# A change to a kernel

A Trainium2 kernel in raw Bass. Each change is traced through the code before it is run; then its result is given, and at the end why.

## The inputs

From the reference program:

~~~python
kernel_name = 'mk_recurrent_d2_jaxref_r8_4c1522'
~~~

The reference program's inputs, by name, type and shape:

~~~text
L0_attn_x: float32 [8, 512, 256]
L0_attn_Wq: float32 [256, 256]
L0_attn_Wk: float32 [64, 256]
L0_attn_Wv: float32 [64, 256]
L0_attn_Wo: float32 [256, 256]
L0_ffn_W1: float32 [1024, 256]
L0_ffn_W2: float32 [256, 1024]
L0_ffn_W3: float32 [1024, 256]
L1_attn_Wq: float32 [256, 256]
L1_attn_Wk: float32 [256, 256]
L1_attn_Wv: float32 [256, 256]
L1_attn_Wo: float32 [256, 256]
L1_attn_lambda_q1: float32 [8]
L1_attn_lambda_k1: float32 [8]
L1_attn_lambda_q2: float32 [8]
L1_attn_lambda_k2: float32 [8]
L1_attn_subln_weight: float32 [16]
L1_ffn_gate_w: float32 [8, 256]
L1_ffn_gate_bias: float32 [8]
L1_ffn_shared_gw: float32 [704, 256]
L1_ffn_shared_dw: float32 [256, 352]
L1_ffn_up_w: float32 [8, 352, 256]
L1_ffn_down_w: float32 [8, 256, 176]
~~~

## The kernel

This version passes the check below. Parts that the changes do not touch are left out, as marked.

~~~python
import math
from contextlib import ExitStack
import concourse.bass as bass
from concourse import mybir
F32 = mybir.dt.float32
F32R = mybir.dt.float32r
BF16 = mybir.dt.bfloat16
I32 = mybir.dt.int32
ALU = mybir.AluOpType
ACT = mybir.ActivationFunctionType
AX = mybir.AxisListType
P = 128
T = 512
NT = T // P
C = 256
KC = C // P
B = 8
G4 = 4
UNITS = (4, 8)
U0 = (0, UNITS[0])
U_ALL = sum(UNITS)
DH = (16, 8)
DV = 16
# ... lines 24 to 26 left out
HT = (8, 14)
J_ALL = sum(HT)
SHARED_T = 3
NE = 8
EH = 176
EPS = 1e-5
LAMBDA_INIT = 0.8 - 0.6 * math.exp(-0.3 * 12)
BIG = 3.0e38
QK_MAX = 1.0e18
RSQRT_MAGIC = 1597463007.0
MROW = P - 1
PACKS = 11
SCORE_PACKS = [(0, g, 1) for g in range(4)] + [(1, g, 1) for g in range(4)] + [(2, 0, 2), (2, 2, 2), (3, 0, 4)]
# ... lines 40 to 47 stand in the diff
PROJ = [
    [(True, 0, 128, 0), (False, 256, 64, 0), (True, 128, 128, 8)],
# ... lines 50 to 55 stand in the diff
    return u in (UNITS[0] - 1, U_ALL - 1)
def layer_tile(j):
    return (0, j) if j < HT[0] else (1, j - HT[0])
def gate_segments(n):
    r, out = P * n, []
    while r < P * n + P:
        e = r // EH
        m = min(EH * (e + 1), P * n + P) - r
        out.append((e, r - P * n, m))
        r += m
    return out
def gated_layers_kernel(nc, x_in, w0_qk, w0_v, w0_o, w_up, w0_down, w1_qk, w1_v, w1_o, w1_down,
                        w1_gate, gate_bias, lambdas, subln, c_ident, c_hadamard, c_dist, c_causal, out):
    with ExitStack() as ctx:
        def sb(name, shape, dt=F32):
            return ctx.enter_context(nc.sbuf_tensor(name, shape, dt))
        def sem(name):
            s = ctx.enter_context(nc.semaphore(name))
            body_sems.append(s)
            return s
        body_sems = []
        dram = lambda name, shape: nc.dram_tensor(name, shape, F32, kind="Internal").ap()
        q_img = [dram(f"q_img{l}", [UNITS[l] * G4, ROWS[l], T]) for l in (0, 1)]
        k_img = [dram("k_img0", [4, ROWS[0], T]), dram("k_img1", [32, ROWS[1], T])]
        gate_img = dram("gate_img", [NE, T])
        up_img = dram("up_img", [J_ALL, P, 2 * T])
        wqk = [sb("wqk0", [P, 2, KC, 320], F32R), sb("wqk1", [P, 2, KC, 512], F32R)]
        wv = [sb("wv0", [P, 2, KC, 64], F32R), sb("wv1", [P, 2, KC, 256], F32R)]
        wgate = sb("wgate", [P, 2, KC, NE], F32R)
        wo = [sb("wo0", [P, KC, C]), sb("wo1", [P, KC, C])]
        wdown = [sb("wdown0", [P, HT[0], C]), sb("wdown1", [P, HT[1], C])]
        bias_e = sb("bias_e", [P, NE])
# ... lines 88 to 93 left out
        dist = sb("dist", [P, T])
        minus_half = sb("minus_half", [P, 4])
        qring = [sb("qring0", [P, 2, G4, T], F32R), sb("qring1", [P, 2, G4, T], F32R)]
        kring = [sb("kring0", [P, 2, T], F32R), sb("kring1", [P, 2, T], F32R)]
        upring = sb("upring", [P, UP_SLOTS, 2, 2, KC, P], F32R)
        gring = sb("gring", [P, 2, T])
        hbuf = sb("hbuf", [P, HT[1], T])
        probs = sb("probs", [P, 2, G4, T])
        slots = probs[:].rearrange("p a g n -> p (a g) n")
        xin = sb("xin", [P, NT, C])
        x = sb("x", [P, NT, C])
        xn = [sb("xn0", [P, NT, C]), sb("xn1", [P, NT, C])]
        xnT = [sb("xnT0", [P, 2, KC, T], F32R), sb("xnT1", [P, 2, KC, T], F32R)]
        v = [sb("v0", [P, NT, NV[0], DV + 1]), sb("v1", [P, NT, NV[1], DV + 1])]
        shared8 = sb("shared8", [P, 2048])
        estrip = shared8[:].rearrange("p (g n) -> p g n", g=G4)
        on = shared8[:].rearrange("p (t h d) -> p t h d", t=NT, h=32)
        o_sb = xn
        oT = slots[:, 6:8, :]
        ot = sb("ot", [P, T])
        tb = sb("tb", [P, T])
        fo = sb("fo", [P, NT, C])
        stats = sb("stats", [P, NT, 6])
        mv = sb("mv", [P, NT, 2])
        rstd = sb("rstd", [P, NT])
        rden = sb("rden", [P, 16])
        nmax = sb("nmax", [P, 2, NT, G4])
        mneg = sb("mneg", [G4, T], F32R)
        rt = sb("rt", [P, 6, NT, NE])
        rs = sb("rs", [P, NT])
        gT = sb("gT", [NE, T])
        nw = sb("nw", [P, 4, 64])
        bank = [ctx.enter_context(nc.psum_tensor(f"bank{i}", [P, 512], F32)) for i in range(8)]
        MX, SC, PV, MISC, FB = bank[0:2], bank[2:4], bank[4], bank[5], bank[6:8]
# ... lines 128 to 146 left out
        tmp8 = hbuf[:, 8:12, :].rearrange("p a n -> p (a n)").rearrange("p (t n) -> p t n", t=HT[0])
# ... lines 148 to 155 left out
        with nc.Block() as block:
# ... lines 157 to 192 left out
            def _(dve):
# ... lines 194 to 199 left out
                for b in (1, 2, 4):
                    for i in range(0, HT[0], 2 * b):
# ... lines 202 to 209 left out
                for i, (stage, w, _) in enumerate(raw):
# ... lines 211 to 222 left out
                nc.vector.memset(rt[:].rearrange("p a t e -> p (a t e)"), BIG)
# ... lines 224 to 226 left out
                for i in (0, 1):
                    nc.vector.tensor_tensor(lam_in[:, 2 * i, :], lam_in[:, 2 * i, :], lam_in[:, 2 * i + 1, :],
                                            ALU.mult).then_inc(s_lam, 1)
# ... lines 230 to 235 left out
                nc.vector.tensor_scalar(gln[:], gln[:], 1.0 - LAMBDA_INIT, None, ALU.mult)
            @block.scalar
            def _(act):
# ... lines 239 to 245 left out
                for t in range(HT[0]):
# ... lines 247 to 251 left out
            def _(pe):
                pe.wait_ge(s_fw, 14)
                pe.wait_ge(s_small, 96)
                for t in range(HT[0]):
                    if t >= 4:
                        pe.wait_ge(s_hade, t - 3)
                    nc.tensor.matmul(bank[t % 4][:, 0:C], hadamard, tmp8[:, t, :], start=True, stop=True).then_inc(s_had, 1)
                pe.wait_ge(s_zero, 1)
                nc.tensor.matmul(PV[:], zero_t[:, 0, 0:P], zero_t[:, 0, :], start=True, stop=True)
        with nc.Block() as block:
            @block.sync
            def _(sp):
                for s in (0, 1):
                    sp.dma_start(kring[0][MROW:MROW + 1, s, :].bitcast(F32), ones_row[0:1, :]).then_inc(s_kones, 16)
                sp.wait_ge(s_kones, 32)
        nc.gpsimd.dma_reset()
        nc.all_engine_barrier()
        for s in body_sems:
            nc.sync.sem_clear(s)
        body_sems.clear()
        two = lambda name: [sem(f"{name}_{l}") for l in (0, 1)]
        s_x = sem("x_loaded")
        s_stat, s_aggr, s_veps, s_rstd = two("stats_ready"), two("moments_ready"), two("var_plus_eps"), two("rstd_ready")
        s_xn, s_xnTp, s_xnhi, s_xnlo = two("xn_ready"), two("xnT_in_psum"), two("xnT_high_ready"), two("xnT_low_ready")
        s_proj, s_pc = two("projection_in_psum"), two("projection_copied")
        s_phi, s_plo = two("projection_high_ready"), two("projection_low_ready")
        s_img = [[sem(f"image_written_{l}_{i}") for i in range(len(PROJ[l]))] for l in (0, 1)]
        s_vp, s_v = two("v_in_psum"), two("v_ready")
        s_rp = sem("router_logits_in_psum")
        s_rtk = sem("router_steps")
        s_rsg = sem("router_tanh_ready")
        s_rT = sem("router_weights_transposed")
        s_rTc = sem("router_weights_copied")
        s_rimg = sem("router_weights_written")
        s_mp, s_mr, s_mT = two("max_scores_in_psum"), two("max_reduced"), two("max_transposed")
        s_mc, s_mrow = two("max_copied"), two("max_row_loaded")
        s_ring = {u: sem(f"ring_of_unit_{u}_loaded") for u in (0, 1)}
        s_ringn = [sem("ring_even_loaded"), sem("ring_odd_loaded")]
        s_sc = sem("scores_in_psum")
# ... lines 291 to 296 stand in the diff
        s_rd = sem("denominators_inverted")
        s_on = sem("outputs_normalised")
        s_up = [sem(f"up_weights_loaded_{i}") for i in range(UP_SLOTS)]
        s_uppre = sem("next_up_weights_loaded")
        s_gr = [sem("expert_weights_loaded_even"), sem("expert_weights_loaded_odd")]
        s_g = sem("gate_half_in_psum")
        s_u = sem("linear_half_in_psum")
        s_t = sem("tanh_ready")
        s_gu = sem("gate_half_used")
        s_h = sem("hidden_ready")
        s_hw = sem("hidden_weighted")
        s_dn = sem("down_in_psum")
        s_fo = sem("ffn_silu_ready")
# ... lines 310 to 325 left out
        def write_images(sp, l, tiles):
            for i in tiles:
# ... lines 328 to 332 left out
                for t, part in enumerate((0, 0, 1) if is_q else (0, 1, 0)):
                    sp.dma_start(img[:, d * t:d * t + d, :], stage(i, part)[0:m, :]).then_inc(s_img[l][i], 16)
        def ring_load(sp, u):
            l = layer_of(u)
            w = u - U0[l]
# ... lines 338 to 351 left out
        def wait_ring(eng, u):
            if u == 0:
                eng.wait_ge(s_ring[0], 32)
            elif u >= 2:
                eng.wait_ge(s_ringn[u % 2], 16 * sum(2 if layer_of(i) == 0 else 5 for i in range(2 + u % 2, u + 1, 2)))
        def max_row(sp, u):
            k, n = mx(u)
            sp.wait_ge(s_mc[k], n + 1)
            sp.dma_start(qring[layer_of(u)][MROW:MROW + 1, u % 2, :, :].bitcast(F32),
                         mneg[:].bitcast(F32)).then_inc(s_mrow[k], 16)
        def up_load(sp, j, done=None):
            if j >= UP_SLOTS:
# ... lines 364 to 372 stand in the diff
        def pe_turn(pe, l, half):
            pe.wait_ge(s_xn[l], half + 1)
            if half:
                pe.wait_ge(s_xnlo[l], KC)
            for k in range(KC):
                for tt in (2 * half, 2 * half + 1):
                    last = nc.tensor.transpose(MX[k][:, tt * P:(tt + 1) * P], xn[l][:, tt, k * P:(k + 1) * P], ident[:])
            last.then_inc(s_xnTp[l], 1)
        def pe_project(pe, l, i):
# ... lines 382 to 385 left out
            product(bk[0:m, :], wqk[l], xnT[l], lambda w, p, k: w[:, p, k, c0:c0 + m],
                    lambda t, p, k: t[:, p, k, :]).then_inc(s_proj[l], 1)
        def pe_v(pe, l):
# ... lines 389 to 391 left out
            for tt in range(NT):
                o = MX[1][:, tt * w:(tt + 1) * w] if l == 0 else (PV, MISC)[tt // 2][:, (tt % 2) * w:(tt % 2 + 1) * w]
                last = product(o, xnT[l], wv[l], lambda t, p, k: t[:, p, k, tt * P:(tt + 1) * P],
                               lambda w_, p, k: w_[:, p, k, :])
            last.then_inc(s_vp[l], 1)
        def pe_max_pack(pe, u, i):
            l, s = layer_of(u), u % 2
            k, before = mx(u)
            n = PACKS * before + i
# ... lines 401 to 411 left out
        def pe_max_turn(pe, u):
            k, n = mx(u)
            pe.wait_ge(s_mr[k], PACKS * (n + 1))
            for qt in range(NT):
                last = nc.tensor.transpose(MISC[0:G4, qt * P:(qt + 1) * P], nmax[:, u % 2, qt, :], ident[:])
            last.then_inc(s_mT[k], 1)
        def pe_score_pack(pe, u, i):
            l, s = layer_of(u), u % 2
            n = PACKS * u + i
            kt, g0, heads = SCORE_PACKS[i]
            w = T - P * kt
            if n >= 2:
                pe.wait_ge(s_exp, n - 1)
            if i == 0 and u:
                pe.wait_ge(s_mrow[1], 16 * u)
            for g in range(g0, g0 + heads):
                last = nc.tensor.matmul(SC[n % 2][:, (g - g0) * w:(g - g0 + 1) * w],
                                        kring[l][:, s, kt * P:(kt + 1) * P],
                                        qring[l][:, s, g, kt * P:T], start=True, stop=True)
            last.then_inc(s_sc, 1)
# ... lines 432 to 437 stand in the diff
                hv = u if l == 0 else 2 * (u - U0[1]) + g // 2
                last = nc.tensor.matmul(PV[32 * g:32 * g + DV + 1, kt * P:T], v[l][:, kt, hv, :],
                                        probs[:, kt % 2, g, 0:T - P * kt], start=(kt == 0),
                                        stop=(kt == NT - 1), skip_group_check=True)
            last.then_inc(s_pv, 1)
        def pe_out_turn(pe, u):
            pe.wait_ge(s_ot, u + 1)
            if not last_of_layer(u):
                pe.wait_ge(s_mc[1], u + 1)
            else:
                pe.wait_ge(s_on, u)
# ... lines 449 to 464 stand in the diff
                pe.wait_ge(s_h, (HT[0], J_ALL)[l])
                if l == 1:
                    pe.wait_ge(s_hw, HT[1] - SHARED_T)
            for j in js:
                last = nc.tensor.matmul(FB[tt // 2][:, (tt % 2) * C:(tt % 2 + 1) * C], hbuf[:, j, tt * P:(tt + 1) * P],
                                        wdown[l][:, j, :], start=(j == 0), stop=(j == HT[l] - 1))
            if tt % 2 and js[-1] == HT[l] - 1:
                last.then_inc(s_dn, 1)
        def pe_o_turn(pe, l):
            pe.wait_ge(s_on, (UNITS[0], U_ALL)[l])
            if l == 1:
                pe.wait_ge(s_rm, RMS_STEPS)
            for k in range(KC):
                for tt in range(NT):
                    last = nc.tensor.transpose((PV, MISC)[k][:, tt * P:(tt + 1) * P], o_sb[l][:, tt, k * P:(k + 1) * P],
                                               ident[:])
                last.then_inc(s_oTt, 1)
        def pe_attention_out(pe, l, half):
            pe.wait_ge(s_oTs, 2 * (l + 1))
            for tt in (2 * half, 2 * half + 1):
                for k in range(KC):
                    last = nc.tensor.matmul(SC[half][:, (tt % 2) * C:(tt % 2 + 1) * C], oT[:, k, tt * P:(tt + 1) * P],
                                            wo[l][:, k, :], start=(k == 0), stop=(k == KC - 1))
            last.then_inc(s_so, 1)
        def act_turn(act, l, half):
            for k in range(KC):
                act.wait_ge(s_xnTp[l], half + 1)
                nc.scalar.copy(xnT[l][:, 0, k, half * 256:half * 256 + 256],
# ... lines 493 to 497 left out
        def act_v(act, l):
            act.wait_ge(s_vp[l], 1)
            if l == 0:
                last = nc.scalar.copy(v[0][:, :, :, 0:DV], MX[1][:, 0:256].rearrange("p (t h d) -> p t h d", t=NT, h=4))
            else:
                for i in range(2):
                    last = nc.scalar.copy(v[1][:, 2 * i:2 * i + 2, :, 0:DV],
                                          (PV, MISC)[i][:].rearrange("p (t h d) -> p t h d", t=2, h=16))
            last.then_inc(s_v[l], 1)
        def act_strips(act, u):
            for g in range(G4):
                last = nc.scalar.activation(estrip[:, g, :], dist[:], ACT.Exp, scale=-SLOPES[4 * u + g])
                if u:
                    last.then_inc(s_es, 1)
# ... lines 512 to 517 left out
        def act_exps(act, u, i):
            n = PACKS * u + i
            kt, g0, heads = SCORE_PACKS[i]
            w = T - P * kt
            act.wait_ge(s_sc, n + 1)
            if 4 * u + kt >= 2:
                act.wait_ge(s_pv, 4 * u + kt - 1)
            if u == U0[1] and i == 0:
                wait_images(act, 1, 4)
            nc.scalar.activation(probs[:, kt % 2, g0:g0 + heads, 0:w],
                                 SC[n % 2][:, 0:heads * w].rearrange("p (g n) -> p g n", g=heads),
                                 ACT.Exp, scale=EXP_SCALE[layer_of(u)]).then_inc(s_exp, 1)
        def act_tanh(act, j):
            act.wait_ge(s_g, j + 1)
            if j:
                act.wait_ge(s_gu, j)
            if j == HT[0]:
                act.wait_ge(s_fo, 2)
            nc.scalar.activation(tb[:], FB[0][:], ACT.Tanh, scale=0.5).then_inc(s_t, 1)
        def act_tanh_down(act, l, half):
            act.wait_ge(s_dn, 2 * l + half + 1)
            act.wait_ge(s_gu, (HT[0], J_ALL)[l])
            if half:
                act.wait_ge(s_fo, 2 * l + half)
            nc.scalar.activation(tb[:], FB[half][:], ACT.Tanh, scale=0.5).then_inc(s_t, 1)
        def act_pv_copy(act, u):
            act.wait_ge(s_pv, 4 * (u + 1))
            if u:
                act.wait_ge(s_oTp, u)
            nc.scalar.copy(ot[:], PV[:]).then_inc(s_ot, 1)
        def act_o_turn(act, l):
            for k in range(KC):
                act.wait_ge(s_oTt, 2 * l + k + 1)
                nc.scalar.copy(oT[:, k, :], (PV, MISC)[k][:]).then_inc(s_oTs, 1)
        def dve_norm(dve, l, half):
# ... lines 553 to 559 left out
            for tt in (2 * half, 2 * half + 1):
                last = nc.vector.tensor_scalar(xn[l][:, tt, :], src[:, tt, :], mv[:, tt, 0:1], rstd[:, tt:tt + 1],
                                               ALU.subtract, ALU.mult)
            last.then_inc(s_xn[l], 1)
# ... lines 564 to 569 left out
        def dve_turn(dve, l, half):
            for k in range(KC):
                dve.wait_ge(s_xnhi[l], 2 * half + k + 1)
                cols = slice(half * 256, half * 256 + 256)
                nc.vector.tensor_tensor(xnT[l][:, 1, k, cols], MX[k][:, cols], xnT[l][:, 0, k, cols].bitcast(F32),
# ... lines 575 to 589 left out
        def dve_maxima(dve, u, i):
# ... lines 591 to 593 left out
            n = PACKS * before + i
            dve.wait_ge(s_mp[k], n + 1)
            if i == 0 and before >= 2:
                dve.wait_ge(s_mT[1], before - 1)
            nc.vector.tensor_reduce(nmax[:, u % 2, qt, g0:g0 + heads],
                                    MX[n % 2][:, 0:heads * w].rearrange("p (g n) -> p g n", g=heads),
                                    AX.X, ALU.max, negate=True).then_inc(s_mr[k], 1)
        def dve_distances(dve, u, kt):
            w = T - P * kt
# ... lines 603 to 610 stand in the diff
                                           ALU.mult).then_inc(s_gu, 1)
        def dve_linear_half(dve, j):
            dve.wait_ge(s_u, j + 1)
            dve.wait_ge(s_gu, j + 1)
            h = hbuf[:, layer_tile(j)[1], :]
            nc.vector.scalar_tensor_tensor(h, h, 0.5, FB[1][:], ALU.mult, ALU.mult).then_inc(s_h, 1)
        def dve_down_half(dve, l, half):
            dve.wait_ge(s_t, (HT[0], J_ALL + 2)[l] + half + 1)
            nc.vector.scalar_tensor_tensor(fo[:, 2 * half:2 * half + 2, :].rearrange("p t c -> p (t c)"), tb[:], 1.0,
                                           FB[half][:], ALU.add, ALU.mult).then_inc(s_fo, 1)
        def dve_normalise(dve, u):
            l = layer_of(u)
            dve.wait_ge(s_oTp, u + 1)
            m = MISC[:].rearrange("p (a c) -> p a c", c=32)
            if u:
                dve.wait_ge(s_on, u)
            nc.vector.reciprocal(rden[:], m[:, :, DV]).then_inc(s_rd, 1)
            dve.wait_ge(s_rd, u + 1)
            if l == 0:
                o = o_sb[0][:, :, 64 * u:64 * u + 64].rearrange("p t (g d) -> p t g d", g=G4)
            else:
                w = u - U0[1]
                o = on[:, :, 4 * w:4 * w + 4, :]
            nc.vector.tensor_tensor(
                o, MISC[:].rearrange("p (t g c) -> p t g c", t=NT, g=G4)[:, :, :, 0:DV],
                rden[:].rearrange("p (t g) -> p t g", t=NT).unsqueeze(3).to_broadcast([P, NT, G4, DV]),
                ALU.mult).then_inc(s_on, 1)
        def dve_router(dve):
            sc, scb, top, two_, w, rep = (rt[:, i] for i in range(6))
            dve.wait_ge(s_rsg, 1)
            nc.vector.tensor_scalar(sc, sc, 1.0, 0.5, ALU.add, ALU.mult).then_inc(s_rtk, 1)
            dve.wait_ge(s_rtk, 1)
            nc.vector.tensor_tensor(scb, sc, bias_e[:].unsqueeze(1).to_broadcast([P, NT, NE]), ALU.add).then_inc(s_rtk, 1)
            dve.wait_ge(s_rtk, 2)
            for tt in range(NT):
                last = nc.vector.max(top[:, tt, :], scb[:, tt, :])
            last.then_inc(s_rtk, 1)
# ... lines 648 to 650 left out
            for tt in range(NT):
                last = nc.vector.match_replace(rep[:, tt, :], two_[:, tt, :], scb[:, tt, :], -BIG)
            last.then_inc(s_rtk, 1)
            dve.wait_ge(s_rtk, 5)
            nc.vector.scalar_tensor_tensor(w, rep, -BIG, sc, ALU.is_equal, ALU.mult).then_inc(s_rtk, 1)
# ... lines 656 to 660 left out
            nc.vector.tensor_tensor(w, w, rs[:].unsqueeze(2).to_broadcast([P, NT, NE]), ALU.mult).then_inc(s_rtk, 1)
        def dve_rms(dve):
# ... lines 663 to 672 left out
            dve.wait_ge(s_on, U_ALL)
            step(nc.vector.scalar_tensor_tensor(o3, pair[:, :, 1, :], lam[:, 5:6], pair[:, :, 0, :], ALU.mult, ALU.add))
            dve.wait_ge(s_xnTp[0], 2)
            step(nc.vector.tensor_tensor(sq, o3, o3, ALU.mult))
            step(nc.vector.tensor_reduce(ms, sq, AX.X, ALU.add))
            step(nc.vector.tensor_scalar(ms, ms, 1.0 / DV, EPS, ALU.mult, ALU.add))
            step(nc.vector.tensor_scalar(sh.bitcast(I32), ms.bitcast(I32), 1, None, ALU.arith_shift_right))
            step(nc.vector.tensor_scalar(y.bitcast(I32), sh.bitcast(I32), -1.0, RSQRT_MAGIC, ALU.mult, ALU.add))
            for _ in range(3):
                step(nc.vector.tensor_tensor(a, y, y, ALU.mult))
                step(nc.vector.scalar_tensor_tensor(a, a, -0.5, ms, ALU.mult, ALU.mult))
                step(nc.vector.scalar_tensor_tensor(y, a, 1.5, y, ALU.add, ALU.mult))
            step(nc.vector.tensor_tensor(o3, o3, y.unsqueeze(2).to_broadcast([P, 64, DV]), ALU.mult))
            nc.vector.tensor_tensor(o3, o3, gln[:].unsqueeze(1).to_broadcast([P, 64, DV]), ALU.mult).then_inc(s_rm, 1)
            assert n + 1 == RMS_STEPS
        def dve_update_x(dve, l, half):
            dve.wait_ge(s_so, 2 * l + half + 1)
            dve.wait_ge(s_fo, 2 * l + half + 1)
            tts = slice(2 * half, 2 * half + 2)
            f = fo[:, tts, :].rearrange("p t c -> p (t c)")
            nc.vector.scalar_tensor_tensor(f, SC[half][:], 0.5, f, ALU.mult, ALU.mult).then_inc(s_gx, 1)
# ... lines 694 to 696 left out
        with nc.Block() as block:
            @block.sync
            def _(sp):
                load_x(sp, slice(0, T))
                for j in range(UP_SLOTS):
# ... lines 702 to 708 left out
                sp.wait_ge(s_uppre, 16 * UP_SLOTS)
                sp.wait_ge(s_mrow[0], 16)
            @block.tensor
            def _(pe):
                for half in (0, 1):
                    pe_turn(pe, 0, half)
                pe.wait_ge(s_xnlo[0], 2 * KC)
# ... lines 716 to 720 left out
                for i in range(PACKS):
# ... lines 722 to 724 left out
            def _(act):
# ... lines 726 to 730 left out
                act_strips(act, 0)
                act_max_copy(act, 0)
            @block.vector
            def _(dve):
# ... lines 735 to 738 left out
                    dve_turn(dve, 0, half)
                for i in range(3):
                    dve_project(dve, 0, i)
                for i in range(PACKS):
                    dve_maxima(dve, 0, i)
            @block.gpsimd
            def _(pool):
                for half in (0, 1):
                    pool_norm(pool, 0, half)
                for i in range(3):
                    pool_project(pool, 0, i)
        nc.all_engine_barrier()
        for s in body_sems:
            nc.sync.sem_clear(s)
        nc.all_engine_barrier()
        with nc.Fori(0, B) as b:
            with nc.Block() as block:
                @block.sync
                def _(sp):
                    def rest_of_unit(u):
                        for j in (TILE_IN.get(u), TILE_AFTER.get(u)):
                            if j is not None and UP_SLOTS <= j + 2 < J_ALL:
                                up_load(sp, j + 2)
                        if not last_of_layer(u) and not last_of_layer(u + 1):
                            sp.wait_ge(s_sc, PACKS * (u + 1))
                            ring_load(sp, u + 2)
                        if not last_of_layer(u):
                            max_row(sp, u + 1)
                    for u in range(UNITS[0]):
# ... lines 768 to 770 left out
                    ring_load(sp, UNITS[0])
                    ring_load(sp, UNITS[0] + 1)
# ... lines 773 to 775 left out
                    max_row(sp, UNITS[0])
                    up_load(sp, FRONT_TILES[-1] + 2)
                    load_x(sp, bass.ds((b + 1) * T, T))
                    for u in range(UNITS[0], U_ALL):
                        rest_of_unit(u)
                    sp.wait_ge(s_u, J_ALL)
                    for j in range(UP_SLOTS):
                        sp.dma_start(upring[:, j].rearrange("p a h k n -> p (a h k n)").bitcast(F32), up_img[j])\
# ... lines 784 to 789 left out
                    sp.dma_start(out[bass.ts(b, T), :].rearrange("(t p) c -> p t c", p=P), x[:]).then_inc(s_out, 16)
                    wait_images(sp, 0, 3)
                    sp.wait_ge(s_ring[1], 32)
                    sp.wait_ge(s_uppre, 16 * UP_SLOTS)
                    sp.wait_ge(s_mrow[0], 16)
                    sp.wait_ge(s_out, 16)
                @block.tensor
                def _(pe):
                    def unit(u):
                        more = not last_of_layer(u)
                        if more:
                            wait_ring(pe, u + 1)
                        for i in range(PACKS):
# ... lines 803 to 825 stand in the diff
                    pe_down(pe, 0, 0)
                    pe_down(pe, 0, 1)
                    pe_o_turn(pe, 0)
                    pe_attention_out(pe, 0, 0)
                    pe_down(pe, 0, 2)
                    pe_down(pe, 0, 3)
                    pe_turn(pe, 1, 0)
                    pe_attention_out(pe, 0, 1)
                    pe_turn(pe, 1, 1)
                    pe.wait_ge(s_xnlo[1], 2 * KC)
# ... lines 836 to 841 left out
                    for tt in range(NT):
                        last = product(MISC[:, tt * NE:(tt + 1) * NE], xnT[1], wgate,
                                       lambda t, p, k: t[:, p, k, tt * P:(tt + 1) * P], lambda w, p, k: w[:, p, k, :])
                    last.then_inc(s_rp, 1)
                    for j in FRONT_TILES[:2]:
                        pe_up(pe, j, 0)
                        pe_up(pe, j, 1)
                    pe.wait_ge(s_rtk, 9)
                    for tt in range(NT):
                        last = nc.tensor.transpose(MISC[0:NE, tt * P:(tt + 1) * P], rt[:, 4, tt, :], ident[:])
                    last.then_inc(s_rT, 1)
                    pe.wait_ge(s_pc[1], 4)
                    wait_ring(pe, UNITS[0])
                    for i in range(PACKS):
                        pe_max_pack(pe, UNITS[0], i)
                        if i in (2, 4):
                            pe_up(pe, FRONT_TILES[2], (2, 4).index(i))
                        if i in (6, 8):
                            pe_up(pe, FRONT_TILES[3], (6, 8).index(i))
                    pe.wait_ge(s_rTc, 1)
                    pe_max_turn(pe, UNITS[0])
                    pe_up(pe, FRONT_TILES[4], 0)
                    pe_up(pe, FRONT_TILES[4], 1)
                    for u in range(UNITS[0], U_ALL):
                        unit(u)
                    pe.wait_ge(s_xnlo[0], 2 * KC)
# ... lines 868 to 870 left out
                    pe_out_turn(pe, U_ALL - 1)
# ... lines 872 to 875 left out
                    work = [(tt, j) for tt in (2, 3) for j in range(HT[1])]
                    done = 0
                    for i in range(PACKS):
                        pe_max_pack(pe, 0, i)
                        upto = len(work) * (i + 1) // PACKS
                        for tt, j in work[done:upto]:
                            pe_down(pe, 1, tt, [j])
                        done = upto
                    pe_o_turn(pe, 1)
                    pe_attention_out(pe, 1, 0)
                    pe_attention_out(pe, 1, 1)
                    pe_max_turn(pe, 0)
                @block.scalar
                def _(act):
# ... lines 890 to 907 stand in the diff
                    act_o_turn(act, 0)
                    act_tanh_down(act, 0, 1)
                    act_turn(act, 1, 0)
                    act_turn(act, 1, 1)
                    act_project(act, 1, 0)
                    act_project(act, 1, 1)
                    act_v(act, 1)
                    act_project(act, 1, 2)
                    act_project(act, 1, 3)
                    act.wait_ge(s_rp, 1)
                    nc.scalar.activation(rt[:, 0].rearrange("p t e -> p (t e)"), MISC[:, 0:NT * NE], ACT.Tanh,
                                         scale=0.5).then_inc(s_rsg, 1)
                    for j in FRONT_TILES[:2]:
                        act_tanh(act, j)
                    act.wait_ge(s_rT, 1)
                    nc.scalar.copy(gT[:], MISC[0:NE, :]).then_inc(s_rTc, 1)
                    for j in FRONT_TILES[2:4]:
                        act_tanh(act, j)
                    act_max_copy(act, UNITS[0])
                    act_tanh(act, FRONT_TILES[4])
                    for u in range(UNITS[0], U_ALL):
# ... lines 929 to 933 left out
                    act_strips(act, 0)
                    act_tanh_down(act, 1, 0)
                    act_tanh_down(act, 1, 1)
                    act_o_turn(act, 1)
                    act.wait_ge(s_mrow[1], 16 * (U_ALL - 1))
                    act_max_copy(act, 0)
                @block.vector
                def _(dve):
                    def unit(u):
                        more = not last_of_layer(u)
# ... lines 944 to 962 stand in the diff
                    dve_update_x(dve, 0, 0)
                    dve_norm(dve, 1, 0)
                    dve_down_half(dve, 0, 1)
                    dve_turn(dve, 1, 0)
                    dve_update_x(dve, 0, 1)
                    dve_norm(dve, 1, 1)
                    dve_turn(dve, 1, 1)
                    for i in range(4):
                        dve_project(dve, 1, i)
                    dve_gate_half(dve, FRONT_TILES[0])
                    dve_linear_half(dve, FRONT_TILES[0])
                    dve_router(dve)
                    dve_gate_half(dve, FRONT_TILES[1])
                    dve_linear_half(dve, FRONT_TILES[1])
                    for i in range(PACKS):
                        dve_maxima(dve, UNITS[0], i)
                        if i == 4:
                            dve_gate_half(dve, FRONT_TILES[2])
                        if i == 6:
                            dve_linear_half(dve, FRONT_TILES[2])
                        if i == 8:
                            dve_gate_half(dve, FRONT_TILES[3])
                    dve_linear_half(dve, FRONT_TILES[3])
                    dve_gate_half(dve, FRONT_TILES[4])
# ... lines 987 to 997 stand in the diff
                    dve_rms(dve)
                    dve_down_half(dve, 1, 0)
                    dve.wait_ge(s_mT[1], U_ALL - 2)
                    for i in range(PACKS):
                        dve_maxima(dve, 0, i)
                    dve_down_half(dve, 1, 1)
                    dve_update_x(dve, 1, 0)
                    dve_update_x(dve, 1, 1)
                def weigh(pool, j):
                    n = j - HT[0] - SHARED_T
                    if n < 0:
                        return
                    pool.wait_ge(s_h, j + 1)
                    pool.wait_ge(s_gr[n % 2], 16 * sum(len(gate_segments(m)) for m in range(n % 2, n + 1, 2)))
                    h = hbuf[:, j - HT[0], :]
                    nc.gpsimd.tensor_tensor(h, h, gring[:, n % 2, :], ALU.mult).then_inc(s_hw, 1)
                def gate_load(pool, j):
                    n = j - HT[0] - SHARED_T
                    if n < 0 or j >= J_ALL:
                        return
                    if n >= 2:
                        pool.wait_ge(s_hw, n - 1)
                    for e, r, m in gate_segments(n):
                        nc.gpsimd.dma_start(gring[r:r + m, n % 2, :],
# ... lines 1022 to 1027 stand in the diff
                        pool_project(pool, 1, i)
                    pool.wait_ge(s_rTc, 1)
                    nc.gpsimd.dma_start(gate_img, gT[:]).then_inc(s_rimg, 16)
                    pool.wait_ge(s_rimg, 16)
                    first = HT[0] + SHARED_T
                    gate_load(pool, first)
                    gate_load(pool, first + 1)
                    for j in FRONT_TILES:
                        if j >= first:
                            weigh(pool, j)
                            gate_load(pool, j + 2)
                    for u in range(UNITS[0], U_ALL):
                        if u == U_ALL - 1:
                            for half in (0, 1):
                                pool_norm(pool, 0, half)
                        for kt in range(NT):
                            pool.wait_ge(s_exp, PACKS * u + PACKS_TO[kt])
                            pr = probs[:, kt % 2, :, 0:P]
                            nc.gpsimd.affine_select(pr, pr, [[0, G4], [1, P]], ALU.is_ge, 0.0, base=0,
                                                    channel_multiplier=-1).then_inc(s_pm, 1)
                            if kt == 0 and u - 1 in TILE_AFTER and u > UNITS[0]:
                                weigh(pool, TILE_AFTER[u - 1])
                                gate_load(pool, TILE_AFTER[u - 1] + 2)
                        if u in TILE_IN:
                            weigh(pool, TILE_IN[u])
                            gate_load(pool, TILE_IN[u] + 2)
                    for i in range(3):
# ... lines 1055 to 1062 stand in the diff
    import concourse.bacc as bacc
    from concourse.bass_utils import run_bass_kernel_spmd
    a = {k: np.asarray(v) for k, v in inputs.items()}
    def chunks(w):
        return np.ascontiguousarray(w.T.reshape(KC, P, -1).transpose(1, 0, 2))
    def up_tiles(gate, lin):
        both = np.stack([gate, lin]).reshape(2, -1, P, KC, P)
        return both.transpose(1, 4, 0, 3, 2).reshape(-1, P, 2 * KC * P)
    def down_tiles(w):
        return np.ascontiguousarray(w.T.reshape(-1, P, C).transpose(1, 0, 2))
# ... lines 1073 to 1077 left out
    down1 = np.concatenate([a["L1_ffn_shared_dw"], pad.T, dn.transpose(1, 0, 2).reshape(C, -1)], axis=1)
# ... lines 1079 to 1081 left out
    d = np.arange(T)[None, :] - np.arange(P)[:, None]
    dist = np.where(d >= 0, np.sqrt(np.maximum(d, 0)), 1.0e30).astype(np.float32)
    causal = np.where(np.arange(P)[None, :] <= np.arange(P)[:, None], 0.0, -BIG).astype(np.float32)
# ... lines 1085 to 1108 left out
    out = nc.dram_tensor("out", (B * T, C), F32, kind="ExternalOutput").ap()
    gated_layers_kernel(nc, *args, out)
    r = run_bass_kernel_spmd(nc, [{"in_" + n: v for n, v in arrays.items()}], core_ids=[0])
    return r.results[0]["out"].reshape(B, T, C)
~~~

## The check

Each version is built for the chip and then run in the instruction-level simulator with its race detector on. The run must end, and the outputs must be finite and agree with the reference within bounds. A version can fail by a data race, a semaphore race, a deadlock, NaN or inf, wrong values, a read of memory that it has not written, or a refusal by the build. The simulator fills memory that was never written with NaN and refuses most reads of bytes that still belong to an earlier tile.

## Change 1, to the kernel above

~~~diff
--- before.py
+++ after.py
@@ -40,8 +40,8 @@
 MAX_PACKS = [(3, g, 1) for g in range(4)] + [(2, g, 1) for g in range(4)] + [(1, 0, 2), (1, 2, 2), (0, 0, 4)]
 PACKS_TO = (4, 8, 10, 11)
 SLOPES = [float((2.0 ** -0.5) ** (h + 1)) for h in range(16)]
-TILE_IN = {0: 0, 1: 2, 2: 4, 3: 6, 4: 13, 5: 15}
-TILE_AFTER = {0: 1, 1: 3, 2: 5, 3: 7, 4: 14, 5: 16, 6: 17, 7: 18, 8: 19, 9: 20, 10: 21}
+TILE_IN = {0: 0, 1: 2, 2: 4, 3: 6, 4: 13}
+TILE_AFTER = {0: 1, 1: 3, 2: 5, 3: 7, 4: 14, 5: 15, 6: 16, 7: 17, 8: 18, 9: 19, 10: 20, 11: 21}
 FRONT_TILES = (8, 9, 10, 11, 12)
 UP_SLOTS = 3
 RMS_STEPS = 17
@@ -50,6 +50,7 @@
     [(True, 0, 128, 0), (False, 256, 128, 0), (True, 128, 128, 16), (False, 384, 128, 16)],
 ]
 PASSES = ((0, 0), (0, 1), (1, 0))
+UP_STEPS = KC * len(PASSES)
 def layer_of(u):
     return 0 if u < UNITS[0] else 1
 def last_of_layer(u):
@@ -291,6 +292,7 @@
         s_exp = sem("exps_ready")
         s_es = sem("distance_factors_ready")
         s_pm = sem("probs_masked")
+        s_pm3 = sem("last_heads_probs_masked")
         s_pv = sem("pv_done")
         s_ot = sem("pv_copied")
         s_oTp = sem("outputs_transposed")
@@ -364,9 +366,10 @@
                 sp.wait_ge(s_u, j - UP_SLOTS + 1)
             sp.dma_start(upring[:, j % UP_SLOTS].rearrange("p a h k n -> p (a h k n)").bitcast(F32), up_img[j])\
                 .then_inc(done or s_up[j % UP_SLOTS], 16)
-        def product(out_ap, a, b, part_a, part_b):
+        def product(out_ap, a, b, part_a, part_b, first=0, count=KC * len(PASSES)):
             steps = [(k, pa, pb) for k in range(KC) for pa, pb in PASSES]
-            for n, (k, pa, pb) in enumerate(steps):
+            for n in range(first, first + count):
+                k, pa, pb = steps[n]
                 last = nc.tensor.matmul(out_ap, part_a(a, pa, k), part_b(b, pb, k), start=(n == 0),
                                         stop=(n == len(steps) - 1))
             return last
@@ -432,6 +435,8 @@
         def pe_pv(pe, u, kt):
             l = layer_of(u)
             pe.wait_ge(s_pm, 4 * u + kt + 1)
+            if l == 0:
+                pe.wait_ge(s_pm3, 4 * u + kt + 1)
             if kt == 0 and u:
                 pe.wait_ge(s_ot, u)
             for g in range(G4):
@@ -449,16 +454,22 @@
             for tt in range(NT):
                 last = nc.tensor.transpose(MISC[:, tt * P:(tt + 1) * P], ot[:, tt * P:(tt + 1) * P], ident[:])
             last.then_inc(s_oTp, 1)
-        def pe_up(pe, j, half):
+        def pe_up(pe, j, half, first=0, count=UP_STEPS):
             l, _ = layer_tile(j)
-            if j:
-                pe.wait_ge((s_gu, s_h)[half], j)
-            if j == HT[0]:
-                pe.wait_ge(s_fo, half + 1)
-            if half == 0 and j >= UP_SLOTS:
-                pe.wait_ge(s_up[j % UP_SLOTS], 16 * (j // UP_SLOTS))
-            product(FB[half][:], upring, xnT[l], lambda w, p, k: w[:, j % UP_SLOTS, p, half, k, :],
-                    lambda t, p, k: t[:, p, k, :]).then_inc((s_g, s_u)[half], 1)
+            if first == 0:
+                if j:
+                    pe.wait_ge((s_gu, s_h)[half], j)
+                if j == HT[0]:
+                    pe.wait_ge(s_fo, half + 1)
+                if half == 0 and j >= UP_SLOTS:
+                    pe.wait_ge(s_up[j % UP_SLOTS], 16 * (j // UP_SLOTS))
+            last = product(FB[half][:], upring, xnT[l], lambda w, p, k: w[:, j % UP_SLOTS, p, half, k, :],
+                           lambda t, p, k: t[:, p, k, :], first, count)
+            if first + count == UP_STEPS:
+                last.then_inc((s_g, s_u)[half], 1)
+        def pe_up_between(pe, j, i):
+            for n in range(2 * UP_STEPS * i // PACKS, 2 * UP_STEPS * (i + 1) // PACKS):
+                pe_up(pe, j, n // UP_STEPS, n % UP_STEPS, 1)
         def pe_down(pe, l, tt, part=None):
             js = range(HT[l]) if part is None else part
             if tt == 0:
@@ -603,8 +614,15 @@
             dve.wait_ge(s_exp, PACKS * u + PACKS_TO[kt])
             if u:
                 dve.wait_ge(s_es, u)
-            pr = probs[:, kt % 2, :, 0:w]
-            nc.vector.scalar_tensor_tensor(pr, pr, BIG, estrip[:, :, 0:w], ALU.min, ALU.mult).then_inc(s_pm, 1)
+            pr = probs[:, kt % 2, 0:3, 0:w]
+            nc.vector.scalar_tensor_tensor(pr, pr, BIG, estrip[:, 0:3, 0:w], ALU.min, ALU.mult).then_inc(s_pm, 1)
+        def pool_distances(pool, u, kt):
+            w = T - P * kt
+            pool.wait_ge(s_exp, PACKS * u + PACKS_TO[kt])
+            if u:
+                pool.wait_ge(s_es, u)
+            pr = probs[:, kt % 2, 3, 0:w]
+            nc.gpsimd.scalar_tensor_tensor(pr, pr, BIG, estrip[:, 3, 0:w], ALU.min, ALU.mult).then_inc(s_pm3, 1)
         def dve_gate_half(dve, j):
             dve.wait_ge(s_t, j + 1 + (2 if j >= HT[0] else 0))
             nc.vector.scalar_tensor_tensor(hbuf[:, layer_tile(j)[1], :], tb[:], 1.0, FB[0][:], ALU.add,
@@ -803,23 +821,24 @@
                             pe_score_pack(pe, u, i)
                             if more:
                                 pe_max_pack(pe, u + 1, i)
-                            if u in TILE_IN and i in (3, 7):
-                                pe_up(pe, TILE_IN[u], (3, 7).index(i))
+                            if u in TILE_IN:
+                                pe_up_between(pe, TILE_IN[u], i)
+                            if i == 2 and u not in U0:
+                                pe_out_turn(pe, u - 1)
+                            if i == 5:
+                                pe_pv(pe, u, 0)
                             if u == U_ALL - 1 and i in (3, 7):
                                 pe_turn(pe, 0, (3, 7).index(i))
-                            if i in (5, 8):
-                                pe_pv(pe, u, (5, 8).index(i))
-                        pe_pv(pe, u, 2)
-                        if u in TILE_AFTER:
-                            pe_up(pe, TILE_AFTER[u], 0)
-                        pe_pv(pe, u, 3)
+                        pe_pv(pe, u, 1)
                         if more:
                             if u:
                                 pe.wait_ge(s_on, u)
                             pe_max_turn(pe, u + 1)
-                        if u in TILE_AFTER:
-                            pe_up(pe, TILE_AFTER[u], 1)
-                        if u < U_ALL - 1:
+                        pe_up(pe, TILE_AFTER[u], 0)
+                        pe_pv(pe, u, 2)
+                        pe_up(pe, TILE_AFTER[u], 1)
+                        pe_pv(pe, u, 3)
+                        if u == UNITS[0] - 1:
                             pe_out_turn(pe, u)
                     for u in range(UNITS[0]):
                         unit(u)
@@ -890,18 +909,21 @@
                     def unit(u):
                         for i in range(PACKS):
                             act_exps(act, u, i)
+                            if i == 1 and u not in U0:
+                                act_pv_copy(act, u - 1)
                             if i == 6 and u in TILE_IN:
                                 act_tanh(act, TILE_IN[u])
                             if u == U_ALL - 1 and i in (5, 9):
                                 act_turn(act, 0, (5, 9).index(i))
-                        if u in TILE_AFTER:
-                            act_tanh(act, TILE_AFTER[u])
-                        act_pv_copy(act, u)
                         if not last_of_layer(u):
                             act_max_copy(act, u + 1)
-                            if layer_of(u) == 0:
-                                act.wait_ge(s_pm, 4 * u + 4)
-                                act_strips(act, u + 1)
+                        act_tanh(act, TILE_AFTER[u])
+                        if u < UNITS[0] - 1:
+                            act.wait_ge(s_pm, 4 * u + 4)
+                            act.wait_ge(s_pm3, 4 * u + 4)
+                            act_strips(act, u + 1)
+                        if last_of_layer(u):
+                            act_pv_copy(act, u)
                     for u in range(UNITS[0]):
                         unit(u)
                     act_tanh_down(act, 0, 0)
@@ -944,19 +966,23 @@
                         for i in range(PACKS):
                             if more:
                                 dve_maxima(dve, u + 1, i)
-                            if layer_of(u) == 0 and i in (3, 7, 9):
-                                dve_distances(dve, u, (3, 7, 9).index(i))
-                            if u in TILE_IN and i == 6:
+                            if layer_of(u) == 0 and i in (4, 8, 10):
+                                dve_distances(dve, u, (4, 8, 10).index(i))
+                            if i == 0 and u not in U0:
+                                dve_linear_half(dve, TILE_AFTER[u - 1])
+                            if i == 4 and u not in U0:
+                                dve_normalise(dve, u - 1)
+                            if u in TILE_IN and i == 7:
                                 dve_gate_half(dve, TILE_IN[u])
-                            if u in TILE_IN and i == 8:
-                                dve_linear_half(dve, TILE_IN[u])
+                        if u in TILE_IN:
+                            dve_linear_half(dve, TILE_IN[u])
                         if layer_of(u) == 0:
                             dve_distances(dve, u, 3)
-                        if u in TILE_AFTER:
-                            dve_gate_half(dve, TILE_AFTER[u])
+                        dve_gate_half(dve, TILE_AFTER[u])
+                        if last_of_layer(u):
                             dve_linear_half(dve, TILE_AFTER[u])
-                        if u < U_ALL - 1:
-                            dve_normalise(dve, u)
+                            if u < U_ALL - 1:
+                                dve_normalise(dve, u)
                     for u in range(UNITS[0]):
                         unit(u)
                     dve_down_half(dve, 0, 0)
@@ -987,11 +1013,15 @@
                     dve_linear_half(dve, FRONT_TILES[4])
                     for u in range(UNITS[0], U_ALL - 1):
                         unit(u)
+                    dve_linear_half(dve, TILE_AFTER[U_ALL - 2])
                     dve.wait_ge(s_x, 16)
                     for half in (0, 1):
                         dve_norm(dve, 0, half)
+                    dve_normalise(dve, U_ALL - 2)
                     for half in (0, 1):
                         dve_turn(dve, 0, half)
+                    dve_gate_half(dve, TILE_AFTER[U_ALL - 1])
+                    dve_linear_half(dve, TILE_AFTER[U_ALL - 1])
                     for i in range(3):
                         dve_project(dve, 0, i)
                     dve_normalise(dve, U_ALL - 1)
@@ -1022,6 +1052,9 @@
                                             gate_img[e].partition_broadcast(m)).then_inc(s_gr[n % 2], 16)
                 @block.gpsimd
                 def _(pool):
+                    for u in range(UNITS[0]):
+                        for kt in range(NT):
+                            pool_distances(pool, u, kt)
                     for half in (0, 1):
                         pool_norm(pool, 1, half)
                     for i in range(4):
@@ -1055,8 +1088,7 @@
                         pool_project(pool, 0, i)
             nc.gpsimd.dma_reset()
             nc.all_engine_barrier()
-            for s in body_sems:
-                nc.sync.sem_clear(s)
+            clear_all()
             nc.all_engine_barrier()
 def kernel(**inputs):
     import numpy as np
~~~

### Trace

1. The hunks, in order.
 - Tile tables: tile 15 leaves `TILE_IN`. `TILE_AFTER` now runs from key 0 to key 11, with tile 21 under key 11.
 - `UP_STEPS` = 2*3 = 6.
 - New semaphore `s_pm3`.
 - `product` gains `first` and `count`.
 - `pe_pv` also waits on `s_pm3` for layer 0.
 - `pe_up` can be cut up, and `pe_up_between` is new; both use banks `FB`, with `s_g` and `s_u`.
 - `dve_distances` takes heads 0 to 2. `pool_distances` takes head 3 of `probs` and `estrip`.
 - The PE, ACT and DVE unit orders move (`PV`, `MISC`, `ot`, `s_ot`, `s_on`, `s_h`).
 - The DVE tail of the batch is reordered around unit 11.
 - Pool gets the layer-0 distances in front.
 - The last hunk replaces the clear loop with `clear_all()`.

2. The cut product. Does `pe_up_between` cover twelve steps once each? The ranges are 12*i//11 to 12*(i+1)//11. i=0 gives step 0, i=5 gives step 5 (60//11=5, 72//11=6), i=6 gives step 6, and i=10 gives 10 and 11. Step 5 has first+count=6, so it raises `s_g`. Step 6 is half 1 with first 0, so it makes the `s_h` wait. Step 11 raises `s_u`. `start` holds only for n==0 and `stop` only for n==5. Other matmuls fall between the steps but go to SC, MX, PV and MISC, not to FB. By the Trainium skill's PSUM page, `first_mm` clears only its own bank, so the partial sums in FB stay. This closes.

3. Head 3 on Pool. `scalar_tensor_tensor` reads and writes SBUF only, so the rule against PSUM is met. For u=0, kt=0 Pool waits `s_exp` >= 4, the four kt=0 packs. For u=1, kt=0 it waits for 15. Pool writes head 3 and DVE writes heads 0 to 2, so the bytes are disjoint. PE waits for both counts before the matmul. `act_exps` reuses a buffer only after `s_pv`. `act_strips(u+1)` waits `s_pm` and `s_pm3` >= 4u+4 before it overwrites `estrip`.

4. `act_strips` raises `s_es` four times per unit, while the reader waits only for u. Could Pool read a half-written strip? The strips of unit u stand before its exps on ACT, a strict FIFO by the Trainium skill, and Pool also needs `s_exp` >= 11u+4. That count comes from ACT instructions after the strips. The count wait is loose, but the exp wait carries the strip writes.

5. The delayed output turn, unit 1. PE at i=2 runs `pe_out_turn(0)`, waiting `s_ot` >= 1 and `s_mc[1]` >= 1. ACT copies max unit 1 at the end of unit 0 and copies PV at i=1 of unit 1, after `s_pv` >= 4. PE issued `pe_pv(0, 3)` at the end of unit 0, so ACT can proceed. PE reaches `pe_pv(1, 0)` at i=5, which waits `s_ot` >= 1. DVE normalises unit 0 at i=4, and `pe_max_turn(2)` waits `s_on` >= 1 before MISC is overwritten. No cycle appears here, and MISC is guarded.

6. Unit 3 takes its turn at the end because `u == UNITS[0] - 1`. ACT copies it under `last_of_layer`, and DVE normalises it under `last_of_layer`. Unit 4 is in `U0`, so nothing is normalised twice. For unit 11, the DVE tail does `dve_normalise(10)` after the two norms and `dve_normalise(11)` after the projections. The `s_on` counts reach 12 in order.

7. The linear halves. For u=5, DVE does linear 14 at i=0. PE issued `pe_up(14, 1)` at the end of unit 4. Tile 20 goes to `dve_linear_half(TILE_AFTER[U_ALL - 2])`, and tile 21 to the added `dve_gate_half` and `dve_linear_half` with `TILE_AFTER[U_ALL - 1]`. `s_h` reaches 22, which is J_ALL.

8. The expert weighting consumes the same tables, and its Pool lines are unchanged. Does every routed tile still get its `weigh`? Routed tiles have n = j-11 >= 0, so they are 11 to 21, eleven of them. Front: `if j >= first` gives 11 and 12. `if u in TILE_IN` for u of 4 or more now gives 13 alone. `kt == 0 and u - 1 in TILE_AFTER and u > UNITS[0]` runs for u=5 to 11, keys 4 to 10, giving tiles 14, 15, 16, 17, 18, 19, 20. The total is 2+1+7 = 10. Key 11, which holds tile 21, would need u=12, and the loop ends at `U_ALL` = 12 exclusive.

9. Was the count right before? The old tables give 11 and 12; 13 and 15; then 14, 16, 17, 18, 19, 20, 21. That is 2+2+7 = 11, which agrees with the constant in `pe.wait_ge(s_hw, HT[1] - SHARED_T)` = 14-3 = 11. So the earlier tables satisfied that wait and the new ones leave `s_hw` at 10.

10. Is another increment of `s_hw` added? The last hunk of Pool begins at `pool_project(pool, 0, i)` and goes straight to `dma_reset`. The Pool body from the front tiles to that loop is printed, and `weigh` holds the only `s_hw` increment there. The front of the Pool hunk adds only `pool_distances`. The gate row for tile 21 is loaded by `gate_load(21)` after `weigh(19)`, but nothing multiplies with it.

11. Who waits? `pe_down(1, ...)` at tt == 0 makes the wait for 11. The call for tt 0 lies in left-out lines, but the printed `work` list covers only tt 2 and 3 of layer 1 and the FB banks need tt 0 and 1, so that call belongs among the left-out lines before `work`. PE stops there. ACT then stops at `act_tanh_down(act, 1, 0)` on `s_dn` >= 3. DVE stops in `dve_down_half(dve, 1, 0)`, and the barrier is never met.

12. `clear_all()`: no printed line defines it and the diff adds no definition. Lines 310 to 325 are among those left out. If it were missing, the build would stop with a name error; the printed lines do not decide this.

13. Weighing. The count of ten against eleven is certain on every schedule and falls in the first trip of the batch loop. The undefined name is only a possibility resting on unseen lines. The data orders of the new Pool and PE work close. The forecast is a hang on `s_hw`, with PE waiting for a tile 21 that Pool never weighs.

Verdict before the run: it deadlocks (chance of passing: 3 in 100).

### Result

The version was refused by the build.

~~~text
ValueError: I-4102: Engine Pool is invalid for TensorScalarPtr instruction. Must be DVE. A scalar_tensor_tensor runs only on the Vector engine (DVE), and the compiler refuses the program. Use nc.vector.scalar_tensor_tensor
  line 1142, in kernel: gated_layers_kernel(nc, *args, out)
  line 1053, in gated_layers_kernel: @block.gpsimd
  line 1057, in _: pool_distances(pool, u, kt)
  line 625, in pool_distances: nc.gpsimd.scalar_tensor_tensor(pr, pr, BIG, estrip[:, 3, 0:w], ALU.min, ALU.mult).then_inc(s_pm3, 1)
~~~

## Trying a fix

The message names `pool_distances`: its `nc.gpsimd.scalar_tensor_tensor` becomes a TensorScalarPtr, which the build allows only on DVE. Step 3 checked memory, not engine. Head 3 needs another Pool form that keeps `inf * 0` out of the masked triangle. `affine_select` clears that triangle, as layer 1 already does without a `min`; a Pool `tensor_tensor` then multiplies by `estrip`. Two dependent instructions need a wait, so `s_pm3` rises twice per tile, and both its readers must count double. Keeping Pool preserves the split.

Steps 8 to 11 hold too: only ten tiles are weighed, and `TILE_AFTER[11]`, tile 21, needs its `weigh` after the unit loop. No printed line or hunk defines `clear_all`, so it is likely undefined; the former loop over `body_sems` does its work.

~~~diff
--- before.py
+++ after.py
@@ -437,5 +437,5 @@
             pe.wait_ge(s_pm, 4 * u + kt + 1)
             if l == 0:
-                pe.wait_ge(s_pm3, 4 * u + kt + 1)
+                pe.wait_ge(s_pm3, 2 * (4 * u + kt + 1))
             if kt == 0 and u:
                 pe.wait_ge(s_ot, u)
@@ -622,6 +622,10 @@
             if u:
                 pool.wait_ge(s_es, u)
+            tri = probs[:, kt % 2, 3, 0:P]
+            nc.gpsimd.affine_select(tri, tri, [[1, P]], ALU.is_ge, 0.0, base=0,
+                                    channel_multiplier=-1).then_inc(s_pm3, 1)
+            pool.wait_ge(s_pm3, 2 * (4 * u + kt) + 1)
             pr = probs[:, kt % 2, 3, 0:w]
-            nc.gpsimd.scalar_tensor_tensor(pr, pr, BIG, estrip[:, 3, 0:w], ALU.min, ALU.mult).then_inc(s_pm3, 1)
+            nc.gpsimd.tensor_tensor(pr, pr, estrip[:, 3, 0:w], ALU.mult).then_inc(s_pm3, 1)
         def dve_gate_half(dve, j):
             dve.wait_ge(s_t, j + 1 + (2 if j >= HT[0] else 0))
@@ -921,5 +925,5 @@
                         if u < UNITS[0] - 1:
                             act.wait_ge(s_pm, 4 * u + 4)
-                            act.wait_ge(s_pm3, 4 * u + 4)
+                            act.wait_ge(s_pm3, 2 * (4 * u + 4))
                             act_strips(act, u + 1)
                         if last_of_layer(u):
@@ -1085,9 +1089,11 @@
                             weigh(pool, TILE_IN[u])
                             gate_load(pool, TILE_IN[u] + 2)
+                    weigh(pool, TILE_AFTER[U_ALL - 1])
                     for i in range(3):
                         pool_project(pool, 0, i)
             nc.gpsimd.dma_reset()
             nc.all_engine_barrier()
-            clear_all()
+            for s in body_sems:
+                nc.sync.sem_clear(s)
             nc.all_engine_barrier()
 def kernel(**inputs):
~~~

Both new Pool instructions have printed precedents on that engine. `s_pm3` ends at 32, and PE and ACT wait for even counts, after the multiply. The last `weigh` brings `s_hw` to 11; its `s_h` of 22 comes from DVE before `dve_project`, so no cycle appears. The risks are an unclamped overflow on a causal entry, the two-dimensional select pattern, and an order race in left-out lines that the refusal hid. A pass is more likely than not. Chance of passing: 75 in 100.

The patched version passed the check.

The pass confirms the patch as a whole, and the refusal is gone; it was not run on a chip. Head 3 stays on Pool. The patch gives up the clamp to `BIG` on head 3's causal entries and takes back the `clear_all()` line. That this name is undefined was a guess at left-out lines, marked likely. No run tested that hunk or the added `weigh` alone, so no run proves either one necessary; for the `weigh`, the count of ten against eleven in the printed lines is the ground.

## Why change 1 failed

The rule that decides the case comes from the message: `scalar_tensor_tensor` runs on the Vector engine alone. No value, count or order enters into it. In the passing kernel the printed layer-0 distance operation stood on `nc.vector`, where one `dve_distances` call covered all four heads. That placement protected these lines.

In the patched version the select zeroes the masked entries before the multiplication, so an infinite exp there does not meet a zero factor. An infinite exp in an unmasked entry would no longer be clamped, a case that the pass does not establish.

On a chip. The build refuses this version, so no program exists and nothing reaches a chip.

The trace in hindsight. Step 3 went wrong. It said "`scalar_tensor_tensor` reads and writes SBUF only, so the rule against PSUM is met". That tests the operand's memory and assumes that the opcode exists on Pool. The printed code gave a warning, not a proof: every other printed `scalar_tensor_tensor` stands on `nc.vector`, while Pool issues `tensor_tensor`, `affine_select` and DMAs.

Step 13 ranked a run-time hang first, although a refusal by the build comes before any run.

Steps 8 to 11 recount correctly. They point to a second fault, likely a hang (not run by itself), which the patched version does not have.

Step 12's doubt about `clear_all()` stays undecided by the runs: the patched version no longer calls it. The call comes after the Pool block, so the Pool refusal is met first.

To carry over. When a change moves an instruction to another engine, check that this opcode is allowed on that engine as well as that its operands' memory is reachable. `scalar_tensor_tensor` is accepted on the Vector engine only.
